# SBUF placement and choice of the second hidden-activation buffer set across the first, row-loop and late FFN passes

A Trainium2 kernel in raw Bass, reviewed for correctness before it was run.

## The reference

~~~python
import numpy as np
import jax
import jax.numpy as jnp
def _softmax(x, axis=-1):
    return jax.nn.softmax(x, axis=axis)
def _gelu(x):
    return jax.nn.gelu(x, approximate=True)
def _silu(x):
    return jax.nn.silu(x)
def _sigmoid(x):
    return jax.nn.sigmoid(x)
def _layernorm(x, axis=-1, eps=1e-05):
    m = jnp.mean(x, axis=axis, keepdims=True)
    v = jnp.var(x, axis=axis, keepdims=True)
    return (x - m) / jnp.sqrt(v + eps)
def _scatter_add(tgt, idx, src, axis=0):
    return tgt.at[idx].add(src)
def _segment_sum(src, seg, n):
    return jax.ops.segment_sum(src, seg, n)
kernel_name = 'mk_macaron_d1_jaxref_r4_38c966'
def setup_inputs(seed: int=0):
    np.random.seed(seed)
    _w = jnp.asarray
    def _L0_attn_setup():
        import jax, jax.numpy as jnp
        import numpy as np
        NUM_HEADS = 16
        CHUNK = 64
        RMS_EPS = 1.1920928955078125e-07
        def _forward(x, w_in, w_out):
            B, S, D = x.shape
            H, hd, C = (NUM_HEADS, D // NUM_HEADS, CHUNK)
            proj = x @ w_in.T
            q, k, v, a, g = jnp.split(proj, 5, axis=-1)
            rs = lambda t: t.reshape(B, S, H, hd)
            q, k, v, a, g = map(rs, (q, k, v, a, g))
            q = q * jax.lax.rsqrt(jnp.mean(q * q, axis=-1, keepdims=True) + RMS_EPS)
            k = jnp.tanh(k)
            a = jnp.clip(jax.nn.sigmoid(a + 2.0), 0.6, 0.9995)
            u = k * v
            NC = S // C
            a_r = a.reshape(B, NC, C, H, hd).transpose(1, 0, 2, 3, 4)
            u_r = u.reshape(B, NC, C, H, hd).transpose(1, 0, 2, 3, 4)
            def step(state, au):
                a_c, u_c = au
                prefix = jnp.cumprod(a_c, axis=1)
                acc = jnp.cumsum(u_c / jnp.maximum(prefix, 1e-06), axis=1)
                states = prefix * (state[:, None] + acc)
                return (states[:, -1], states)
            state0 = jnp.zeros((B, H, hd), dtype=jnp.float32)
            _, mem = jax.lax.scan(step, state0, (a_r, u_r))
            memory = mem.transpose(1, 0, 2, 3, 4).reshape(B, S, H, hd)
            gate = jax.nn.sigmoid(g)
            y = gate * (q * memory) + (1.0 - gate) * v
            return y.reshape(B, S, D) @ w_out.T
        key = jax.random.key(seed)
        k1, k2, k3 = jax.random.split(key, 3)
        B, S, D = (2, 1024, 512)
        x = jax.random.normal(k1, (B, S, D), dtype=jnp.float32)
        w_in = jax.random.normal(k2, (5 * D, D), dtype=jnp.float32) * 0.02
        w_out = jax.random.normal(k3, (D, D), dtype=jnp.float32) * 0.02
        return {'x': x, 'w_in': w_in, 'w_out': w_out}
    _L0_attn_in = _L0_attn_setup()
    def _L0_ffn_setup():
        import jax, jax.numpy as jnp
        import numpy as np
        B, S, D, E, TOPK, H = (8, 512, 512, 8, 2, 16)
        DH = D // H
        FH = D // H
        ROUTE_LEN = 512
        key = jax.random.key(seed)
        ks = jax.random.split(key, 8)
        s = 0.02
        return {'x': jax.random.normal(ks[0], (B, S, D), jnp.float32), 'switch_w': jax.random.normal(ks[1], (E, D * ROUTE_LEN), jnp.float32) * s, 'switch_b': jnp.zeros((E,), jnp.float32), 'w1': jax.random.normal(ks[2], (E, FH, DH), jnp.float32) * s, 'b1': jnp.zeros((E, FH), jnp.float32), 'w2': jax.random.normal(ks[3], (E, DH, FH), jnp.float32) * s, 'b2': jnp.zeros((E, DH), jnp.float32), 'w3': jax.random.normal(ks[4], (D, D), jnp.float32) * s, 'b3': jnp.zeros((D,), jnp.float32)}
    _L0_ffn_in = _L0_ffn_setup()
    _d = {'L0_attn_x': _L0_attn_in['x'], 'L0_attn_w_in': _L0_attn_in['w_in'], 'L0_attn_w_out': _L0_attn_in['w_out'], 'L0_ffn_switch_w': _L0_ffn_in['switch_w'], 'L0_ffn_switch_b': _L0_ffn_in['switch_b'], 'L0_ffn_w1': _L0_ffn_in['w1'], 'L0_ffn_b1': _L0_ffn_in['b1'], 'L0_ffn_w2': _L0_ffn_in['w2'], 'L0_ffn_b2': _L0_ffn_in['b2'], 'L0_ffn_w3': _L0_ffn_in['w3'], 'L0_ffn_b3': _L0_ffn_in['b3']}
    _x0 = _d['L0_attn_x']
    _d['L0_attn_x'] = jax.random.normal(jax.random.fold_in(jax.random.key(seed), 1), (4, 512, 512), dtype=_x0.dtype)
    del _x0
    return _d
def reference(L0_attn_x, L0_attn_w_in, L0_attn_w_out, L0_ffn_switch_w, L0_ffn_switch_b, L0_ffn_w1, L0_ffn_b1, L0_ffn_w2, L0_ffn_b2, L0_ffn_w3, L0_ffn_b3):
    def _L0_attn_ref(x, w_in, w_out):
        import jax, jax.numpy as jnp
        import numpy as np
        NUM_HEADS = 16
        CHUNK = 64
        RMS_EPS = 1.1920928955078125e-07
        def _forward(x, w_in, w_out):
            B, S, D = x.shape
            H, hd, C = (NUM_HEADS, D // NUM_HEADS, CHUNK)
            proj = x @ w_in.T
            q, k, v, a, g = jnp.split(proj, 5, axis=-1)
            rs = lambda t: t.reshape(B, S, H, hd)
            q, k, v, a, g = map(rs, (q, k, v, a, g))
            q = q * jax.lax.rsqrt(jnp.mean(q * q, axis=-1, keepdims=True) + RMS_EPS)
            k = jnp.tanh(k)
            a = jnp.clip(jax.nn.sigmoid(a + 2.0), 0.6, 0.9995)
            u = k * v
            NC = S // C
            a_r = a.reshape(B, NC, C, H, hd).transpose(1, 0, 2, 3, 4)
            u_r = u.reshape(B, NC, C, H, hd).transpose(1, 0, 2, 3, 4)
            def step(state, au):
                a_c, u_c = au
                prefix = jnp.cumprod(a_c, axis=1)
                acc = jnp.cumsum(u_c / jnp.maximum(prefix, 1e-06), axis=1)
                states = prefix * (state[:, None] + acc)
                return (states[:, -1], states)
            state0 = jnp.zeros((B, H, hd), dtype=jnp.float32)
            _, mem = jax.lax.scan(step, state0, (a_r, u_r))
            memory = mem.transpose(1, 0, 2, 3, 4).reshape(B, S, H, hd)
            gate = jax.nn.sigmoid(g)
            y = gate * (q * memory) + (1.0 - gate) * v
            return y.reshape(B, S, D) @ w_out.T
        return _forward(x, w_in, w_out)
    def _L0_ffn_ref(x, switch_w, switch_b, w1, b1, w2, b2, w3, b3):
        import jax, jax.numpy as jnp
        import numpy as np
        B, S, D, E, TOPK, H = (8, 512, 512, 8, 2, 16)
        DH = D // H
        FH = D // H
        ROUTE_LEN = 512
        b, s, d = x.shape
        x0 = x[:, :ROUTE_LEN].reshape(b, -1)
        logits = x0 @ switch_w.T + switch_b
        probs = jax.nn.softmax(logits, axis=-1)
        gate, top_idx = jax.lax.top_k(probs, TOPK)
        xh = x.reshape(b, s, H, DH).transpose(0, 2, 1, 3)
        w1s, b1s = (w1[top_idx], b1[top_idx])
        w2s, b2s = (w2[top_idx], b2[top_idx])
        h = jnp.einsum('bhsd,bkfd->bkhsf', xh, w1s) + b1s[:, :, None, None, :]
        h = jax.nn.gelu(h, approximate=False)
        o = jnp.einsum('bkhsf,bkdf->bkhsd', h, w2s) + b2s[:, :, None, None, :]
        o = (o * gate[:, :, None, None, None]).sum(axis=1)
        o = o.transpose(0, 2, 1, 3).reshape(b, s, d)
        out = x + o
        return out @ w3.T + b3
    x = L0_attn_x
    x = x + 0.5 * _L0_ffn_ref(_layernorm(x, axis=-1), L0_ffn_switch_w, L0_ffn_switch_b, L0_ffn_w1, L0_ffn_b1, L0_ffn_w2, L0_ffn_b2, L0_ffn_w3, L0_ffn_b3)
    x = x + _L0_attn_ref(_layernorm(x, axis=-1), L0_attn_w_in, L0_attn_w_out)
    x = x + 0.5 * _L0_ffn_ref(_layernorm(x, axis=-1), L0_ffn_switch_w, L0_ffn_switch_b, L0_ffn_w1, L0_ffn_b1, L0_ffn_w2, L0_ffn_b2, L0_ffn_w3, L0_ffn_b3)
    return x
_drawn_inputs = setup_inputs
def setup_inputs(seed=0):
    import zlib
    import numpy as np
    out = dict(_drawn_inputs(seed))
    spreads = {'L0_ffn_switch_b': (0.0, 0.1),
     'L0_ffn_b1': (0.0, 0.8),
     'L0_ffn_b2': (0.0, 0.1),
     'L0_ffn_b3': (0.0, 0.1)}
    factors = {'L0_ffn_w1': 8.0, 'L0_ffn_w2': 8.0}
    for name, (base, spread) in spreads.items():
        noise = np.random.default_rng([zlib.crc32(name.encode()), seed]).standard_normal(out[name].shape)
        drawn = base * np.exp(spread * noise) if base else spread * noise
        out[name] = jnp.asarray(drawn.astype(out[name].dtype))
    for name, factor in factors.items():
        out[name] = (out[name] * factor).astype(out[name].dtype)
    return out
~~~

## The kernel before

This version read memory that it had not written, or went out of bounds:

~~~text
RuntimeError: Attempt to read data for sbuf tensor win_lo (id: 16) accessed memory that's potentially conflicting with
  - hf1 (line 50, 
~~~

Parts that the change does not touch are left out, as marked.

~~~python
from contextlib import ExitStack
import concourse.bass as bass
from concourse import mybir
P = 128
ALU = mybir.AluOpType
ACT = mybir.ActivationFunctionType
AX = mybir.AxisListType
F32 = mybir.dt.float32
F32R = mybir.dt.float32r
BF16 = mybir.dt.bfloat16
B, S, D = 4, 512, 512
NT = S // P
KC = D // P
E, TOPK = 8, 2
HD = 32
HPC = P // HD
CHUNK = 64
ROLES = 5
GUARD = 1e-6
LN_EPS = 1e-5
RMS_EPS = 1.1920928955078125e-07
A_MIN, A_MAX = 0.6, 0.9995
LEAST = 1.2e-38
FB = HD + 1
RT = 4
RC = HD // RT
TABLES = D + 2 * FB * E + 2 * E
PAIR = 2
HALF = PAIR * HD
RAW_SLOT = (2, 0, 1, 1)
JOB_Q, JOB_A, JOB_V, JOB_K, JOB_G = range(ROLES)
IN_JOBS = ROLES * KC
H_JOBS = TOPK * KC
HID = 2
class Steps:
    def __init__(self, eng, sem):
        self.eng, self.sem, self.base, self.n = eng, sem, 0, 0
    def mark(self, ins):
        self.n += 1
        ins.then_inc(self.sem, 1)
        return self.base + self.n
    def wait(self, value):
        self.eng.wait_ge(self.sem, value)
    def do(self, ins):
        self.wait(self.mark(ins))
def macaron_kernel(nc, x, w_in, w_out, switch_w, tables_in, w3, out):
    x2_dram = nc.dram_tensor("x2_dram", (B, S, D), F32).ap()
    with ExitStack() as ctx:
        def sb(name, shape, dt=F32, into=ctx):
            return into.enter_context(nc.sbuf_tensor(name, shape, dt))
        def sem(name):
            return ctx.enter_context(nc.semaphore(name))
        with ExitStack() as region:
            route_w = sb("route_w", [P, NT, D // HD, E, HD], into=region)
        with ExitStack() as region:
            z_hi1 = sb("z_hi1", [P, KC, S], F32R, into=region)
            z_lo1 = sb("z_lo1", [P, KC, S], F32R, into=region)
            xa1 = sb("xa1", [P, NT, D], into=region)
            xt_hi1 = sb("xt_hi1", [P, KC, S], F32R, into=region)
            xt_lo1 = sb("xt_lo1", [P, KC, S], F32R, into=region)
            hf1 = sb("hf1", [P, TOPK, S], into=region)
            h_hi1 = sb("h_hi1", [P, TOPK, S], F32R, into=region)
            h_lo1 = sb("h_lo1", [P, TOPK, S], F32R, into=region)
        win_hi = sb("win_hi", [P, KC, ROLES, KC, P], F32R)
        win_lo = sb("win_lo", [P, KC, ROLES, KC, P], BF16)
        gt = sb("gt", [P, S])
        starts = sb("starts", [P, S])
        w3_hi = sb("w3_hi", [P, KC, D], F32R)
        with ExitStack() as region:
            x_chunk2 = sb("x_chunk2", [P, B, D], into=region)
        with ExitStack() as region:
            w3_raw = sb("w3_raw", [P, KC, D], into=region)
        w3_lo = sb("w3_lo", [P, KC, D], F32R)
        wo_hi = sb("wo_hi", [P, KC, D], F32R)
        with ExitStack() as region:
            x_chunk3 = sb("x_chunk3", [P, B, D], into=region)
        with ExitStack() as region:
            wo_raw = sb("wo_raw", [P, KC, D], into=region)
        wo_lo = sb("wo_lo", [P, KC, D], F32R)
        xa = sb("xa", [P, NT, D])
        x1 = sb("x1", [P, NT, D])
        xnw = sb("xnw", [P, NT * D])
        with ExitStack() as region:
            xnr = sb("xnr", [P, NT * D], into=region)
        z_lo = sb("z_lo", [P, KC, S], F32R)
        with ExitStack() as region:
            xh = sb("xh", [P, KC, S], F32R, into=region)
            xl = sb("xl", [P, KC, S], F32R, into=region)
            xbf = sb("xbf", [P, KC, S], BF16, into=region)
            prod = sb("prod", [P, TOPK, FB, E], into=region)
            w_diag = sb("w_diag", [P, TOPK, PAIR, HD], into=region)
            sb("diag_pad", [P, P], into=region)
            sb("gv_pad", [P, S], into=region)
            sb("r1_pad", [P, 2048 - TOPK * FB * E - TOPK * P - S], into=region)
            pref = sb("pref", [P, S], into=region)
            kt = sb("kt", [P, S], into=region)
            vt = sb("vt", [P, S], into=region)
            rs_wide = sb("rs_wide", [P, NT, HPC, HD], into=region)
        with ExitStack() as region:
            sb("xn_pad", [P, 2 * KC * S + KC * S // 2], into=region)
            xn_h = sb("xn_h", [P, NT * D], into=region)
            xn_z = sb("xn_z", [P, NT * D], into=region)
        xt_hi = sb("xt_hi", [P, KC, S], F32R)
        xt_lo = sb("xt_lo", [P, KC, S], F32R)
        hf = sb("hf", [P, TOPK, S])
        h_hi = sb("h_hi", [P, TOPK, S], F32R)
        h_lo = sb("h_lo", [P, TOPK, S], F32R)
        z_hi = sb("z_hi", [P, KC, S], F32R)
        with ExitStack() as region:
            raw = sb("raw", [P, 3, ROLES * KC * P], into=region)
        with ExitStack() as region:
            prod_late = sb("prod_late", [P, TOPK, FB, E], into=region)
            w_diag_late = sb("w_diag_late", [P, TOPK, PAIR, HD], into=region)
            set1 = [sb("w1_sel1", [P, TOPK, HD], into=region), sb("w2_sel1", [P, FB], into=region),
                    sb("w1_hi1", [P, P], F32R, into=region), sb("w1_lo1", [P, P], F32R, into=region),
                    sb("w2_hi1", [P, 3, HALF], F32R, into=region), sb("w2_lo1", [P, 3, HALF], F32R, into=region)]
        y_hi = sb("y_hi", [P, KC, S], F32R)
        y_lo = sb("y_lo", [P, KC, S], F32R)
        x1p = sb("x1p", [P, NT, D])
        with ExitStack() as region:
            xn_0 = sb("xn_0", [P, NT * D], into=region)
        decay = sb("decay", [P, S])
        qt = sb("qt", [P, S])
        q_sq = sb("q_sq", [P, S])
        yt = sb("yt", [P, S])
        ident_r = sb("ident_r", [P, P], F32R)
        ident = ident_r[:].bitcast(F32)
        ones = sb("ones", [P, P])
        heads = sb("heads", [P, HD])
        head_of = heads[:, 0:HPC]
        q_sum = sb("q_sum", [P, P])
        diag = sb("diag", [P, RC])
        row_part = sb("row_part", [P, RT, B])
        row_of = sb("row_of", [P, B])
        tables = sb("tables", [P, TABLES])
        b3_half = tables[:, 0:D]
        tab = [tables[:, D + k * FB * E:D + (k + 1) * FB * E].rearrange("p (f e) -> p f e", e=E) for k in range(2)]
        b2_tab = tables[:, D + 2 * FB * E:D + 2 * FB * E + E]
        sw_bias = tables[:, D + 2 * FB * E + E:TABLES]
        pair_of = sb("pair_of", [P, PAIR])
        set0 = [sb("w1_sel0", [P, TOPK, HD]), sb("w2_sel0", [P, FB]),
                sb("w1_hi0", [P, P], F32R), sb("w1_lo0", [P, P], F32R),
                sb("w2_hi0", [P, 3, HALF], F32R), sb("w2_lo0", [P, 3, HALF], F32R)]
        stats = sb("stats", [P, NT, 6])
        mv = sb("mv", [P, B, NT, 2])
        rstd = sb("rstd", [P, B, NT])
        neg_mu = sb("neg_mu", [P, B, NT])
        shift = sb("shift", [P, B, NT])
        mv1 = sb("mv1", [P, NT, 2])
        rstd1 = sb("rstd1", [P, NT])
        neg_half = sb("neg_half", [P, NT * HPC])
        ms = sb("ms", [P, NT * HPC])
        rs = sb("rs", [P, NT * HPC])
        two = sb("two", [P, 1])
        rms_eps = sb("rms_eps", [P, 1])
        table_out = sb("table_out", [P, 1])
        part = sb("part", [P, E])
        lmix = sb("lmix", [P, B, E])
        lg = sb("lg", [P, B, E])
        probs = sb("probs", [P, B, E])
        eq = sb("eq", [P, B, E])
        ahead = sb("ahead", [P, E, E])
        half_of = sb("half_of", [P, 1])
        red = sb("red", [P, B])
        fence = sb("fence", [P, 1])
        place = sb("place", [P, B, E])
        pick_g = sb("pick_g", [P, B, E])
        gate_p = sb("gate_p", [P, B])
        b2_col = sb("b2_col", [P, B])
        b2_row = sb("b2_row", [P, 1])
        def weights(of):
            return dict(sel=of[0:2], w1_hi=of[2], w1_lo=of[3], w2_hi=of[4], w2_lo=of[5])
        ffn0 = dict(weights(set0), z_hi=z_hi, z_lo=z_lo, xt_hi=xt_hi,
                    xt_lo=xt_lo, prod=prod, w_diag=w_diag)
        late0 = dict(ffn0, prod=prod_late, w_diag=w_diag_late)
        late1 = dict(weights(set1), z_hi=z_hi1, z_lo=z_lo1, xt_hi=xt_hi1,
                     xt_lo=xt_lo1, prod=prod_late, w_diag=w_diag_late)
        hid0 = (hf, h_hi, h_lo)
        hid1 = (hf1, h_hi1, h_lo1)
        first_chunk = [xa, x1p, x_chunk2, x_chunk3]
        def is_late(f):
            return isinstance(f, int) and f >= B
        def ffn_set(f):
            return (late1 if f % 2 else late0) if is_late(f) else ffn0
        def ffn_input(f):
            if isinstance(f, int) and f > B:
                return ((xa1, s_xa1, 16), (x1p, s_xa2, 16), (xa, s_xa, 16 * (B + 1)))[f - B - 1]
            if isinstance(f, int) and f == 0:
                return xa, s_x0, NT - 1
            return xa, s_xa, 16 * f
        def is_first(f):
            return isinstance(f, int) and f == 0
        def hid_set(f, c):
            return hid1 if c % 2 else hid0
        banks = [ctx.enter_context(nc.psum_tensor(f"bank{i}", [P, 512], F32)) for i in range(8)]
        in_bank = banks[0:4]
        t_bank = banks[4:6]
        o_bank = banks[6:8]
        x_bank = t_bank + in_bank[0:2]
        h_bank = in_bank[2:4]
        s_small = sem("s_small")
        s_b3l = sem("s_b3l")
        s_xr = [sem(f"s_xr{i}") for i in range(2)]
        s_xc = [sem(f"s_xc{t}") for t in range(NT)]
        s_x0 = sem("s_x0")
        SW_PARTS = [1, 1, 4, 4]
        s_sw = [[sem(f"s_sw{t}_{i}") for i in range(parts)] for t, parts in enumerate(SW_PARTS)]
        s_swl = sem("s_swl")
        s_xa = sem("s_xa")
        s_xa1 = sem("s_xa1")
        s_xa2 = sem("s_xa2")
        s_raw = [sem(f"s_raw{i}") for i in range(6)]
        s_x2 = sem("s_x2")
        s_out = [sem(f"s_out{t}") for t in range(NT)]
        s_pc = sem("s_pc")
        s_b3 = sem("s_b3")
        s_w3h = sem("s_w3h")
        s_woh = sem("s_woh")
        s_whi = sem("s_whi")
        s_wlo = sem("s_wlo")
        s_w3l = sem("s_w3l")
        s_wol = sem("s_wol")
        s_rv = sem("s_rv")
        s_rp = sem("s_rp")
        s_rn = sem("s_rn")
        s_rs2 = sem("s_rs2")
        s_rna = sem("s_rna")
        s_rm = sem("s_rm")
        s_mix = sem("s_mix")
        s_lg = sem("s_lg")
        s_sh = sem("s_sh")
        s_exp = sem("s_exp")
        s_sel = [sem("s_sel1"), sem("s_sel2")]
        s_b1 = sem("s_b1")
        s_xn = sem("s_xn")
        s_xb = sem("s_xb")
        s_t1 = sem("s_t1")
        s_t1e = sem("s_t1e")
        s_xtl = sem("s_xtl")
        s_h = sem("s_h")
        s_gelu = sem("s_gelu")
        s_hh = sem("s_hh")
        s_hl = sem("s_hl")
        s_ob = sem("s_ob")
        s_obf = sem("s_obf")
        s_zh = sem("s_zh")
        s_v1 = sem("s_v1")
        s_p1 = sem("s_p1")
        s_xn1 = sem("s_xn1")
        s_t2 = sem("s_t2")
        s_t2h = sem("s_t2h")
        s_t2a = sem("s_t2a")
        s_t2v = sem("s_t2v")
        s_in = sem("s_in")
        s_ina = sem("s_ina")
        s_sq = sem("s_sq")
        s_ms = sem("s_ms")
        s_mq = sem("s_mq")
        s_mt = sem("s_mt")
        s_mse = sem("s_mse")
        s_rs = sem("s_rs")
        s_rsw = sem("s_rsw")
        s_rst = sem("s_rst")
        s_qn = sem("s_qn")
        s_qm = sem("s_qm")
        s_y = sem("s_y")
        s_yh = sem("s_yh")
        s_yl = sem("s_yl")
        s_ve = sem("s_ve")
        s_po = sem("s_po")
        s_pad = sem("s_pad")
        FIRST = ["O0", "O1", "O2", "O3", "W0", "W1", "W2", "W3"]
        ROW = ["A0", "A1", "O0", "O1", "O2", "A2", "O3", "W0", "W1", "W2", "W3", "A3"]
        ROW_OUT = ["A0", "A1", "A2", "W0", "W1", "W2", "W3", "A3"]
        row_base = len(FIRST)
        last_base = row_base + (B - 1) * len(ROW)
        late_base = last_base + NT
        def out_bank(name):
            return x_bank[int(name[1])] if name[0] == "O" else o_bank[int(name[1]) % 2]
        def row_bank(name):
            return x_bank[int(name[1])] if name[0] == "O" else o_bank[ROW_OUT.index(name) % 2]
        last_bank = o_bank + t_bank
        def job_first(name):
            return FIRST.index(name)
        def job_row(b, name):
            return b * len(ROW) + (row_base + ROW.index(name))
        def job_last(name):
            return last_base + int(name[1])
        def b2_of(f):
            if isinstance(f, int):
                return b2_col[:, f % B:f % B + 1]
            return b2_row[:]
        def job_ffn(f, name):
            if is_late(f):
                return job_late(f, name)
            return job_first(name) if isinstance(f, int) and f == 0 else job_row(f - 1, name)
        def job_late(f, name):
            n, r = int(name[1]), f - B
            if name[0] == "O":
                return late_base + (n if r == 0 else KC + 8 * (r - 1) + 2 * n + 1)
            return late_base + KC + (8 * r + 2 * n if r < B - 1 else 8 * (B - 1) + n)
        EVENTS = [(0, t, 0, B) for t in range(NT)]
        EVENTS += [(1, t, 0, B - 1) for t in range(NT)]
        EVENTS += [(1, t, B - 1, B) for t in range(NT)]
        FEW, LAST = NT, 2 * NT
        xn_of = [[xnw, xnr, xnw, xnr], [xnw, xnr, xn_h, xn_z]]
        def normed(n):
            _, t, lo, hi = EVENTS[n]
            if n < FEW + 2:
                return n + 1
            assert n >= LAST
            return n - 1
        LATE_PIECES = []
        for c in range(KC):
            LATE_PIECES.append((ROLES * (c + 1), [(10 * c, 10 * c + 10), (40 + 5 * c, 45 + 5 * c)]))
        def mm3(pe, res, a_hi, a_lo, b_hi, b_lo, start, stop, onto=False):
            pe.matmul(res, a_hi, b_hi, start=start, stop=False, skip_group_check=onto)
            pe.matmul(res, a_hi, b_lo, start=False, stop=False, skip_group_check=onto)
            return pe.matmul(res, a_lo, b_hi, start=False, stop=stop, skip_group_check=onto)
        block = ctx.enter_context(nc.Block())
        @block.sync
        def _(sp):
            def row_of(src, f):
                return src[f].rearrange("(t p) d -> p t d", p=P)
            def chunk_load(src, t, rows):
                dst = xa if t % 2 == 0 else x1p
                sp.dma_start(dst[:, 0:rows], src[0:rows, t * P:(t + 1) * P, :].rearrange("b p d -> p b d")
                             ).then_inc(s_xr[t % 2], 16)
            def first_load(t):
                sp.dma_start(first_chunk[t][:], x[:, t * P:(t + 1) * P, :].rearrange("b p d -> p b d")
                             ).then_inc(s_xc[t], 16)
            def weight_load(t):
                n = E * D // SW_PARTS[t]
                src = switch_w[:, t].rearrange("p d e c -> p (d e c)")
                dst = route_w[:, t].rearrange("p d e c -> p (d e c)")
                for i in range(SW_PARTS[t]):
                    sp.dma_start(dst[:, i * n:(i + 1) * n], src[:, i * n:(i + 1) * n]).then_inc(s_sw[t][i], 16)
            first_load(0)
            for t in range(NT - 1):
                first_load(t + 1)
                weight_load(t)
            sp.dma_start(b3_half, tables_in[:, 0:D]).then_inc(s_b3l, 16)
            weight_load(NT - 1)
            sp.dma_start(tables[:, D:TABLES], tables_in[:, D:TABLES]).then_inc(s_small, 16)
            sp.wait_ge(s_x0, 2)
            sp.wait_ge(s_rn, normed(2))
            sp.wait_ge(s_sw[NT - 1][1], 16)
            sp.dma_start(w3_raw[:], w3).then_inc(s_raw[0], 16)
            sp.dma_start(raw[:, 2, :], w_in[0]).then_inc(s_raw[2], 16)
            sp.dma_start(raw[:, 0, :], w_in[1]).then_inc(s_raw[3], 16)
            sp.dma_start(raw[:, 1, :], w_in[2]).then_inc(s_raw[4], 16)
            sp.wait_ge(s_x0, 3)
            sp.wait_ge(s_rn, normed(3))
            sp.dma_start(wo_raw[:], w_out).then_inc(s_raw[1], 16)
            sp.wait_ge(s_wlo, 3)
            sp.dma_start(raw[:, 1, :], w_in[3]).then_inc(s_raw[5], 16)
            def store_x2(b, t, src, job):
                sp.wait_ge(s_obf, job + 1)
                sp.dma_start(x2_dram[b, t * P:(t + 1) * P, :], src[:, t, :]).then_inc(s_x2, 16)
            with sp.Fori(0, B - 1) as b:
                sp.wait_ge(s_obf, b * len(ROW) + row_base)
                sp.dma_start(xa[:], row_of(x, b + 1)).then_inc(s_xa, 16)
                for t in range(NT):
                    store_x2(b, t, x1p, job_row(b, f"A{t}"))
            sp.wait_ge(s_x2, 16 * NT * (B - 1))
            sp.wait_ge(s_obf, last_base)
            chunk_load(x2_dram, 0, B - 1)
            chunk_load(x2_dram, 1, B - 1)
            def late_weights(c):
                jobs, spans = LATE_PIECES[c]
                sp.wait_ge(s_in, IN_JOBS * (B - 1) + jobs)
                for g in spans:
                    late_piece(*g)
            def late_piece(lo, hi):
                cols = slice(lo * E * HD, hi * E * HD)
                sp.dma_start(route_w[:].rearrange("p t d e c -> p (t d e c)")[:, cols],
                             switch_w.rearrange("p t d e c -> p (t d e c)")[:, cols]).then_inc(s_swl, 16)
            late_weights(0)
            sp.wait_ge(s_rn, normed(FEW))
            chunk_load(x2_dram, 2, B - 1)
            late_weights(1)
            sp.wait_ge(s_rn, normed(FEW + 1))
            chunk_load(x2_dram, 3, B - 1)
            late_weights(2)
            sp.wait_ge(s_rna, 1)
            sp.dma_start(xa[:], row_of(x2_dram, 0)).then_inc(s_xa, 16)
            late_weights(3)
            sp.wait_ge(s_y, KC * B)
            late_piece(60, 64)
            sp.wait_ge(s_rm, 2 * NT)
            sp.dma_start(xa1[:], row_of(x2_dram, 1)).then_inc(s_xa1, 16)
            sp.wait_ge(s_xa1, 16)
            for t in range(NT):
                store_x2(B - 1, t, x1, job_last(f"A{t}"))
# ... lines 395 to 406 left out
        def _(pe):
# ... lines 408 to 437 left out
            def t1(f, c, after_row, after_ffn):
# ... lines 439 to 442 left out
                elif after_row is not None:
                    if c < 2:
                        pe.wait_ge(s_mse if c == 0 else s_qn, KC * (after_row + 1))
                    else:
                        pe.wait_ge(s_ina, IN_JOBS * after_row + 15 + c)
                    if is_late(f):
                        pe.wait_ge(s_obf, late_base)
                for t in range(NT):
# ... lines 451 to 541 left out
            IN_HEAD = (JOB_Q, JOB_A)
# ... lines 543 to 706 left out
        def _(act):
# ... lines 708 to 716 left out
            def gelu(f, c):
                if c == 0:
                    act.wait_ge(s_b1, f + 1)
                for k in range(TOPK):
                    act.wait_ge(s_h, H_JOBS * f + TOPK * c + k + 1)
                    if not (is_first(f) and c < 2):
                        act.wait_ge(s_hl, H_JOBS * f + TOPK * (c - HID) + k + 1)
                    act.activation(hid_set(f, c)[0][:, k, :], h_bank[k][:], ACT.Gelu,
                                   bias=ffn_set(f)["sel"][1][:, HD:FB]).then_inc(s_gelu, 1)
            def hidden_hi(f, c, read_job):
                src, hi, _ = hid_set(f, c)
                if read_job is not None:
                    act.wait_ge(s_ob, read_job + 1)
                for k in range(TOPK):
                    act.wait_ge(s_gelu, H_JOBS * f + TOPK * c + k + 1)
                    act.activation(hi[:, k, :], src[:, k, :], ACT.Copy).then_inc(s_hh, 1)
            def second_hi(f, c):
# ... lines 734 to 736 left out
                elif c >= HID:
                    act.wait_ge(s_ob, job_ffn(f, f"O{c - HID}") + 1)
                act.wait_ge(s_gelu, H_JOBS * f + TOPK * c + TOPK)
                act.activation(hi[:, 1, :], src[:, 1, :], ACT.Copy).then_inc(s_hh, 1)
            def z_out(f, c):
# ... lines 742 to 999 left out
        def _(ve):
# ... lines 1001 to 1063 left out
            def gate(phase):
# ... lines 1065 to 1068 left out
                m = own.mark(ve.scalar_tensor_tensor(out=pick_g[:], in0=place[:], scalar=half_of[:], in1=probs[:],
                                                     op0=ALU.is_equal, op1=ALU.mult))
                n = own.mark(ve.scalar_tensor_tensor(out=eq[:], in0=place[:], scalar=float(TOPK), in1=probs[:],
                                                     op0=ALU.is_lt, op1=ALU.mult))
                own.wait(m)
# ... lines 1074 to 1078 left out
            def select(row, f, n, gates=lambda: None):
                use = ffn_set(f)
                w_diag = use["w_diag"]
                if n == 0:
                    prod, out = use["prod"][:, :, 0:HD, :], use["sel"][0]
                    for k in range(TOPK):
                        m = own.mark(ve.scalar_tensor_tensor(
                            out=prod[:, k], in0=place[:, bass.ds(row, 1), :].to_broadcast([P, HD, E]),
                            scalar=float(k), in1=tab[0][:, 0:HD, :], op0=ALU.is_equal, op1=ALU.mult))
                    own.wait(m)
                    for k in range(TOPK):
                        m = own.mark(ve.tensor_reduce(out[:, k, :], prod[:, k], AX.X, ALU.add))
                    own.wait(m)
                    for k in range(TOPK):
                        m = own.mark(ve.tensor_tensor(
                            w_diag[:, k], out[:, k, :].unsqueeze(1).to_broadcast([P, PAIR, HD]),
# ... lines 1095 to 1098 left out
                else:
# ... lines 1100 to 1106 left out
                    own.do(ve.scalar_tensor_tensor(
                        out=w_diag[:, 0], in0=out[:, 0:HD].unsqueeze(1).to_broadcast([P, PAIR, HD]),
                        scalar=gate_p[:, bass.ds(row, 1)], in1=pair_of[:].unsqueeze(2).to_broadcast([P, PAIR, HD]),
                        op0=ALU.mult, op1=ALU.mult))
                    if is_late(f):
                        ve.wait_ge(s_pad, 2)
                    full = w_diag[:, 0].rearrange("p j c -> p (j c)")
# ... lines 1114 to 1125 left out
            def split_hidden(f, c, read_job):
                src, hi, lo = hid_set(f, c)
                for k in range(TOPK):
                    ve.wait_ge(s_gelu, H_JOBS * f + TOPK * c + k + 1)
                    if k == 0 and read_job is not None:
                        ve.wait_ge(s_ob, read_job + 1)
# ... lines 1132 to 1136 left out
            def hidden_lo(f, c):
                src, hi, lo = hid_set(f, c)
                for k in range(TOPK):
                    ve.wait_ge(s_hh, H_JOBS * (f - B) + TOPK * c + KC * B + k + 1)
                    ve.tensor_tensor(lo[:, k, :], src[:, k, :], hi[:, k, :], ALU.subtract).then_inc(s_hl, 1)
            def xt_split(f, c):
# ... lines 1143 to 1347 left out
VE_ROW_STEPS = 56
def kernel(**inputs):
# ... lines 1350 to 1354 left out
    tables = np.concatenate([
        np.tile(a["b3"], (P, 1)),
        np.tile(a["w1"].transpose(2, 1, 0).reshape(HD, HD * E), (HPC, 1)), np.zeros((P, E), np.float32),
        np.tile(a["w2"].transpose(2, 1, 0).reshape(HD, HD * E), (HPC, 1)), np.tile(a["b1"].T, (HPC, 1)),
        np.tile(a["b2"].T, (HPC, 1)),
        np.tile(a["switch_b"], (P, 1))], axis=1)
# ... lines 1361 to 1370 left out
    for name, arr in arrays.items():
        arr = np.ascontiguousarray(arr)
        feed[f"in_{name}"] = arr
        args.append(nc.dram_tensor(f"in_{name}", arr.shape, mybir.dt.from_np(arr.dtype), kind="ExternalInput").ap())
    args.append(nc.dram_tensor("out_0", (B, S, D), F32, kind="ExternalOutput").ap())
# ... lines 1376 to 1379 left out
~~~

## The change

The FFN hidden activations are double-buffered by chunk parity: even chunks use `hid0` and odd chunks use a second set. The old second set `hid1` shares its bytes with `win_lo`, which the row loop needs for every attention projection. The change adds a third set, `hid_row`, in the space of the spent `raw` weight staging buffer and uses it for odd chunks of the row-loop FFNs. The first and late FFN passes keep `hid1`.

~~~diff
--- before.py
+++ after.py
@@ -113,8 +113,11 @@
             w_diag_late = sb("w_diag_late", [P, TOPK, PAIR, HD], into=region)
             set1 = [sb("w1_sel1", [P, TOPK, HD], into=region), sb("w2_sel1", [P, FB], into=region),
                     sb("w1_hi1", [P, P], F32R, into=region), sb("w1_lo1", [P, P], F32R, into=region),
                     sb("w2_hi1", [P, 3, HALF], F32R, into=region), sb("w2_lo1", [P, 3, HALF], F32R, into=region)]
+            hf_row = sb("hf_row", [P, TOPK, S], into=region)
+            h_hi_row = sb("h_hi_row", [P, TOPK, S], F32R, into=region)
+            h_lo_row = sb("h_lo_row", [P, TOPK, S], F32R, into=region)
         y_hi = sb("y_hi", [P, KC, S], F32R)
         y_lo = sb("y_lo", [P, KC, S], F32R)
         x1p = sb("x1p", [P, NT, D])
         with ExitStack() as region:
@@ -176,8 +179,9 @@
         late1 = dict(weights(set1), z_hi=z_hi1, z_lo=z_lo1, xt_hi=xt_hi1,
                      xt_lo=xt_lo1, prod=prod_late, w_diag=w_diag_late)
         hid0 = (hf, h_hi, h_lo)
         hid1 = (hf1, h_hi1, h_lo1)
+        hid_row = (hf_row, h_hi_row, h_lo_row)
         first_chunk = [xa, x1p, x_chunk2, x_chunk3]
         def is_late(f):
             return isinstance(f, int) and f >= B
         def ffn_set(f):
@@ -190,9 +194,11 @@
             return xa, s_xa, 16 * f
         def is_first(f):
             return isinstance(f, int) and f == 0
         def hid_set(f, c):
-            return hid1 if c % 2 else hid0
+            if c % 2 == 0:
+                return hid0
+            return hid1 if is_first(f) or is_late(f) else hid_row
         banks = [ctx.enter_context(nc.psum_tensor(f"bank{i}", [P, 512], F32)) for i in range(8)]
         in_bank = banks[0:4]
         t_bank = banks[4:6]
         o_bank = banks[6:8]
~~~

## The check

The check is the build for the chip, then a run in the instruction-level simulator with its race detector on. The run must end, and the outputs must be finite and agree with the reference within bounds. The ways it can end:

A. it passes
B. a data race: two accesses to the same memory (SBUF, PSUM or DRAM) that nothing orders, a PSUM bank conflict among them
C. a semaphore race: a wait that different increments can meet, or an increment or clear that is not ordered with a wait and can change what the wait sees
D. deadlock or hang: instructions wait on each other for ever, whether the build finds the cycle, the simulator stops, or the run times out
E. NaN or inf turns up in an output or on the way
F. wrong values: finite, but they differ from the reference by more than the check allows
G. a read of memory that was never written or still holds another tile's data, or an access out of bounds
H. the build refuses the kernel: no space, an operand or instruction that the hardware rules do not allow, or a check of the builder such as low-precision accumulation
I. the chip stops the program with an error

## The review, before the run

**Placement.** `sb(..., into=region)` releases its bytes when the region closes, so the next tensor starts where the region started. The overlay of `hf1` on `win_lo` in the reported error confirms this. Offsets below count bytes per partition from the start of `raw`, before any padding.

- `raw` covers 0..30720.
- The second region holds `prod_late` (2112), `w_diag_late` (512) and `set1` (2948), ending at 5572.
- The new tensors follow: `hf_row` 5572..9668, `h_hi_row` 9668..13764, `h_lo_row` 13764..17860.
- The region then closes, and the permanent tensors start at 0 again: `y_hi` 0..8192, `y_lo` 8192..16384, `x1p` 16384..24576.

So `hid_row` shares bytes with three tensors of the row loop as well as with `raw`.

- `hf_row` covers the end of `y_hi` chunk 2 (columns 369 up), all of `y_hi` chunk 3 and the start of `y_lo` chunk 0.
- `h_hi_row` lies inside `y_lo`.
- `h_lo_row` covers the end of `y_lo` and `x1p[:, 0, 0:369]`.

`prod_late` and `set1` can lie there because the late FFNs run once the attention output is done. `hid_row` is used inside the row loop.

**Lifetime of y (least trusted place).** In `ROW = ["A0", "A1", "O0", "O1", "O2", "A2", "O3", "W0", ... "A3"]`, the A jobs are the attention output of row b: `store_x2(b, t, x1p, job_row(b, f"A{t}"))` stores them. They must read `y_hi` and `y_lo`. The O jobs belong to FFN b+1, since `job_ffn` maps f to `job_row(f - 1, name)`.

- O1 and O3 consume odd chunks, now in `hid_row`.
- O1's hidden data must be written before O1, while A2 and A3 come later.
- A3 follows even W3, so its slice `y_hi[:, 3, 384:512]` was overwritten by the odd-chunk gelu.
- No reordering of waits helps, because the job order itself makes both tensors live together.

**Waits.** `gelu` waits on `s_b1`, `s_h` and `s_hl`. `split_hidden` adds `s_gelu` and `s_ob` for `read_job`. No visible wait covers A2 or A3, and none could without reversing the job order. If the h matmuls of chunk 1 precede A0 or A1 on PE, the gelu write is also unordered with their reads of y.

**x1p.** A0's result sits in `x1p[:, 0, :]` until its DMA to `x2_dram` reads it. `h_lo_row` writes 369 columns of that slice, and no shown wait on `s_x2` in `split_hidden` protects it. This could appear as a race or as a conflicting read.

**How it shows.** The simulator refused a read of `win_lo` last written through `hf1`. The same check should meet PE reading `y_hi` or `y_lo` over `hf_row` or `h_hi_row`. By A2 the gelu and the read are ordered through O1, so a refused read fits better than a race. A race is the main rival, through A0/A1 or the `x1p` store.

**First pass.** `is_first` keeps `hid1` over `win_lo`. That is sound only if the `win_lo` splits follow FFN 0's odd chunks, and the code shown does not settle this. If they come earlier, the old error returns unchanged.

**Checked and found safe.**
- `hid_set` resolves correctly: f=0 and f>=4 are plain integers and take `hid1`; a symbolic f takes `hid_row`.
- Space: the region ends at 17860, below the 30720 of `raw`, so peak SBUF use does not grow.
- `raw` itself is only staging for `w_in`, loaded by SP before its row loop.
- Late FFNs: `t1` waits for `s_obf` to reach `late_base`, after the last row's projections, so `win_lo` is dead.
- Shapes and dtypes of `hid_row` match `hid0` and `hid1`.
- The change touches no semaphore increment or wait value, so no new deadlock is expected.

Chances: A 3%, B 27%, C 1%, D 2%, E 2%, F 5%, G 58%, H 1%, I 1%.

Forecast: G

## The result

The version failed with a data race.

~~~text
RaceCondition: Single-core race (core 0)
WRITE(h_lo_row) without proper synchronization with prior op READ(x1p) that updates s_x2 to 16, but this WRITE only waited on s_x2 >= 0. The prior op is SDMA packets on HWDGE queue of SP (qSPDynamicHW) engines 0,1,2,3,4,5,6,7,8,9,10,11,12,13,14,15 (#23 on engine 0).
Prior Instruction I-104 :  SP DMACopy out=[dt.float32@x2_dram_set:R[SP_tmp_102][[512, 128], [1, 512]], R64[SP_bcreg1_lo:SP_bcreg1_hi]] in=[dt.float32@x1p_set:[[2048, 128], [1, 512]], R64[SP_bcreg1_lo:SP_bcreg1_hi]] queue=qSPDynamicHW mode=Copy oob_is_err=True cce_op=AluOpType.bypass single_packet=False ant_dge_precooked=True  update:S[s_x2]+=16
Current Instruction I-4657 : DVE TensorTensor wait:S[s_hh]>=6 out=[dt.float32r@h_lo_row_set+512:[[1024, 128], [1, 512]]] in=[dt.float32@hf_row_set+512:[[1024, 128], [1, 512]], dt.float32r@h_hi_row_set+512:[[1024, 128], [1, 512]]] op=AluOpType.subtract  update:S[s_hl]++1
~~~

## The repair

A later version passed the same check. Against the failing version:

~~~diff
--- before.py
+++ after.py
@@ -73,18 +73,21 @@
         w3_lo = sb("w3_lo", [P, KC, D], F32R)
         wo_hi = sb("wo_hi", [P, KC, D], F32R)
         with ExitStack() as region:
             x_chunk3 = sb("x_chunk3", [P, B, D], into=region)
         with ExitStack() as region:
             wo_raw = sb("wo_raw", [P, KC, D], into=region)
         wo_lo = sb("wo_lo", [P, KC, D], F32R)
         xa = sb("xa", [P, NT, D])
         x1 = sb("x1", [P, NT, D])
+        with ExitStack() as region:
+            h_hi_row = sb("h_hi_row", [P, TOPK, S], F32R, into=region)
+            h_lo_row = sb("h_lo_row", [P, TOPK, S], F32R, into=region)
         xnw = sb("xnw", [P, NT * D])
         with ExitStack() as region:
             xnr = sb("xnr", [P, NT * D], into=region)
         z_lo = sb("z_lo", [P, KC, S], F32R)
         with ExitStack() as region:
             xh = sb("xh", [P, KC, S], F32R, into=region)
             xl = sb("xl", [P, KC, S], F32R, into=region)
             xbf = sb("xbf", [P, KC, S], BF16, into=region)
             prod = sb("prod", [P, TOPK, FB, E], into=region)
@@ -108,26 +111,25 @@
         z_hi = sb("z_hi", [P, KC, S], F32R)
         with ExitStack() as region:
             raw = sb("raw", [P, 3, ROLES * KC * P], into=region)
         with ExitStack() as region:
             prod_late = sb("prod_late", [P, TOPK, FB, E], into=region)
             w_diag_late = sb("w_diag_late", [P, TOPK, PAIR, HD], into=region)
             set1 = [sb("w1_sel1", [P, TOPK, HD], into=region), sb("w2_sel1", [P, FB], into=region),
                     sb("w1_hi1", [P, P], F32R, into=region), sb("w1_lo1", [P, P], F32R, into=region),
                     sb("w2_hi1", [P, 3, HALF], F32R, into=region), sb("w2_lo1", [P, 3, HALF], F32R, into=region)]
-            hf_row = sb("hf_row", [P, TOPK, S], into=region)
-            h_hi_row = sb("h_hi_row", [P, TOPK, S], F32R, into=region)
-            h_lo_row = sb("h_lo_row", [P, TOPK, S], F32R, into=region)
         y_hi = sb("y_hi", [P, KC, S], F32R)
         y_lo = sb("y_lo", [P, KC, S], F32R)
         x1p = sb("x1p", [P, NT, D])
         with ExitStack() as region:
             xn_0 = sb("xn_0", [P, NT * D], into=region)
+        with ExitStack() as region:
+            hf_row = sb("hf_row", [P, TOPK, S], into=region)
         decay = sb("decay", [P, S])
         qt = sb("qt", [P, S])
         q_sq = sb("q_sq", [P, S])
         yt = sb("yt", [P, S])
         ident_r = sb("ident_r", [P, P], F32R)
         ident = ident_r[:].bitcast(F32)
         ones = sb("ones", [P, P])
         heads = sb("heads", [P, HD])
         head_of = heads[:, 0:HPC]
~~~

## Which parts matter

Each of these was run through the same check:

- only the part of the repair at lines 82 to 82 (from `xnw = sb("xnw", [P, NT * D])`) of the failing version: was refused by the build ("ValueError: Tensor name 'h_hi_row' already used (TensorDebugInfo(tensor_name='h_hi_row', format='NHC', shape=VecI64([128, 2, 512]))) /   line 1385, in kernel: macaron_kernel(nc, *args) /   line 121, in macaron_kernel: h_hi_row = sb("h_hi_row", [P, TOPK, S], F32R, into=region)")
- only the part of the repair at lines 125 to 125 (from `decay = sb("decay", [P, S])`) of the failing version: was refused by the build ("ValueError: Tensor name 'hf_row' already used (TensorDebugInfo(tensor_name='hf_row', format='NHC', shape=VecI64([128, 2, 512]))) /   line 1384, in kernel: macaron_kernel(nc, *args) /   line 126, in macaron_kernel: hf_row = sb("hf_row", [P, TOPK, S], into=region)")
- the repair without its part at lines 117 to 119 (from `hf_row = sb("hf_row", [P, TOPK, S], into=region)`) of the failing version: was refused by the build ("ValueError: Tensor name 'h_hi_row' already used (TensorDebugInfo(tensor_name='h_hi_row', format='NHC', shape=VecI64([128, 2, 512]))) /   line 1387, in kernel: macaron_kernel(nc, *args) /   line 121, in macaron_kernel: h_hi_row = sb("h_hi_row", [P, TOPK, S], F32R, into=region)")

## Why

**The fault.** The change puts `hid_row` into a region that is released just before `y_hi`, `y_lo` and `x1p` are allocated. All three are live in the row loop, where `hid_row` is used.

Count bytes per partition from the start of `raw`, assuming no padding. `prod_late`, `w_diag_late` and `set1` end at 5572. `hf_row` is then 5572..9668, `h_hi_row` 9668..13764 and `h_lo_row` 13764..17860. After the region closes, `y_hi` is 0..8192, `y_lo` 8192..16384 and `x1p` 16384..24576.

`h_lo_row[:, 0, :]` ends at 15812 and misses `x1p`. `h_lo_row[:, 1, :]` is 15812..17860, so its columns 143..511 lie on `x1p[:, 0, 0:369]`. This matches the message: the write is at `h_lo_row_set+512`, the k=1 half, and the `x1p` read shows no element offset, the t=0 slice.

**Order of events.**
- SP's read raises `s_x2` to 16. It is therefore the first `store_x2` of trip b=0, for A0. SP issues it after `sp.wait_ge(s_obf, job + 1)`, with job 8, so at 9.
- The DVE write waits for `s_hh>=6`. The base `KC * B` in `hidden_lo` implies one `second_hi` per chunk before the late passes, so FFN 0 gives 4 and 6 means chunk 1 of FFN 1. That is also trip b=0, and `hid_set` returns `hid_row` there.
- The DVE had "only waited on s_x2 >= 0". Nothing keeps the subtract behind the DMA's read of A0's result.

**The repair.** Three moves work together.
- `h_lo_row` leaves `x1p`. This removes the reported pair.
- `h_hi_row` and `h_lo_row` now occupy 4096 + 4096 bytes, exactly the size of `xnw`. The visible uses of `xnw` are the routing events before and after the row loop.
- `hf_row` now occupies 4096 bytes at the start of `decay`, the size of `decay` plus `qt`. This takes it off `y_hi` and `y_lo`.

This is a cure, because the conflicting bytes are no longer shared. No semaphore changed. `hid_row` and the branch in `hid_set` are untouched: sending the row loop's odd chunks to a third set was sound, and the fault lay in where that set was placed. Keeping `hid1` for FFN 0 is also unchanged, and the later version passes with it.

**What the part runs show.** All three were refused with `Tensor name ... already used`. They show only that the old declarations must go when new ones are added. They do not show which move was needed.

**Not settled.** Moving `h_lo_row` alone would remove this message (not run). By the job order O0, O1, A2, the overlay on `y_hi` and `y_lo` would then probably fail too (not run). A wait on `s_x2` before the subtract would order this pair but leave the overlay on y (not run). The lines that order `hf_row` against `decay` and `qt` are left out; only the passing check vouches for them.

## On a chip

Yes, it could do harm: the DVE could overwrite part of A0's result (369 columns counted without padding) before the DMA has read them, and `x2_dram` would hold wrong values with no error. The page "Trainium Architecture — The Big Picture" of the Trainium skill says that engines synchronise only through semaphores and that unsynced access to the same memory is a real hazard. Whether the timing would hit is not shown; the overlay on y would also corrupt A2 and A3 if they read y after O1, as the job list suggests.

## The review in hindsight

The review named the cause and chose another letter. It worked out that `h_lo_row` "writes 369 columns of that slice" of `x1p`, and that "no shown wait on `s_x2` in `split_hidden` protects it". That is the reported pair. It gave B 27% and G 58%.

The step that went wrong was "By A2 the gelu and the read are ordered through O1, so a refused read fits better than a race." What it says of A2 may well hold, but it ranked the overlay on y above the `x1p` store without putting the two in time.

Its own text held the order: "O1's hidden data must be written before O1, while A2 and A3 come later." The k=1 subtract for chunk 1 is part of that hidden data, so if PE follows the job list the write onto `x1p` comes before A2's read of y. A0 heads `ROW`, so its store is due around that time. On that order the unordered pair is met before a refused read at A2 can occur.

Splitting `h_lo_row` by k would also have pinned down the writing instruction: k=0 ends at 15812, short of `x1p` at 16384, and only k=1 reaches it.

Its doubt about `hid1` in the first pass is answered by the later version, which keeps that choice and passes.

## What to carry to other kernels

When a tensor is moved into a released region, list by byte range every later tensor that lands on it, not only the one the region used to hold, and check each against the loop where the newcomer is used. A DMA store is still a reader of its source after issue, so a writer to overlapping bytes needs an order that follows the store's read, such as one from its completion semaphore. When one overlay causes several conflicts, sort them by program order before predicting which the checker reports first.
